# A change to a kernel

A Trainium2 kernel in raw Bass. Each change is traced through the code before it is run; then its result is given, and at the end why.

## The inputs

From the reference program:

~~~python
kernel_name = 'mk_seq_postln_d2_jaxref_r4_341c7e'
~~~

The reference program's inputs, by name, type and shape:

~~~text
L0_attn_x: float32 [4, 512, 512]
L0_attn_qk_w: float32 [512, 512]
L0_attn_vg_w: float32 [1024, 512]
L0_attn_o_w: float32 [512, 512]
L0_attn_a_w: float32 [16, 512]
L0_attn_b_w: float32 [16, 512]
L0_attn_b_bias: float32 [16]
L0_attn_beta_bias: float32 [16]
L0_attn_A_log: float32 [16]
L0_attn_dt_bias: float32 [16]
L0_attn_q_conv_w: float32 [256, 1, 4]
L0_attn_k_conv_w: float32 [256, 1, 4]
L0_attn_v_conv_w: float32 [512, 1, 4]
L0_ffn_gate_weight: float32 [8, 512]
L0_ffn_gate_up_weights: float32 [8, 704, 512]
L0_ffn_down_weights: float32 [8, 512, 352]
L0_ffn_shared_gate_up: float32 [1408, 512]
L0_ffn_shared_down: float32 [512, 704]
L1_attn_in_proj_w: float32 [2048, 512]
L1_attn_conv_w: float32 [1024, 4]
L1_attn_conv_b: float32 [1024]
L1_attn_x_proj_w: float32 [160, 1024]
L1_attn_dt_proj_w: float32 [1024, 128]
L1_attn_dt_proj_b: float32 [1024]
L1_attn_A_log: float32 [1024, 16]
L1_attn_D: float32 [1024]
L1_attn_out_proj_w: float32 [512, 1024]
L1_ffn_W_up: float32 [2048, 512]
L1_ffn_W_gate: float32 [2048, 512]
L1_ffn_W_down: float32 [512, 2048]
~~~

## The kernel

This version passes the check below. Parts that the changes do not touch are left out, as marked.

~~~python
from contextlib import ExitStack
import numpy as np
import concourse.bass as bass
from concourse import mybir
F32 = mybir.dt.float32
F32R = mybir.dt.float32r
U32 = mybir.dt.uint32
ALU = mybir.AluOpType
ACT = mybir.ActivationFunctionType
AX_X = mybir.AxisListType.X
ds = bass.ds
P = 128
B, T, D = 4, 512, 512
KT = D // P
NTOK = B * T
H, DK, DV = 16, 16, 32
CH = 16
NCH = T // CH
HG = 2
TL = HG * B
SCALE = DK ** -0.5
NQKV = 8
# ... lines 23 to 37 left out
    def link(self, ins):
        self.n += 1
        ins.then_inc(self.sem, 1)
        self.eng.wait_ge(self.sem, self.base + self.n)
STAGE = 4
def build(nc, a, out):
    ctx = ExitStack()
    with ctx:
# ... lines 46 to 75 left out
        ar = sb("arena", [P, 47104])
        def view(at, size, pat=None, **kw):
            v = ar[:, at:at + size]
            return v.rearrange(pat, **kw) if pat else v
# ... lines 80 to 92 left out
        EX = 36864
        acc = view(EX, 1024, "p (s t) -> p s t", s=2)
        qks = view(EX + 1024, 2048, "p (c t) -> p c t", c=4)
        sq = view(EX + 3072, 2048, "p (c t) -> p c t", c=4)
        gst = view(EX + 5120, 2048, "p (c t) -> p c t", c=4)
        vst = view(EX + 7168, 2048, "p (c t) -> p c t", c=4)
        rows = view(EX + 9216, 1024, "p (s t) -> p s t", s=2)
# ... lines 100 to 107 left out
        tmpA = sb("tmpA", [P, 4, 512])
        dec = sb("dec", [P, 4, TL * NCH])
        bcol, nbg, gC, dcol = (dec[:, i].rearrange("p (l c) -> p l c", l=TL) for i in range(4))
        tA = tmpA[:].rearrange("p a t -> p (a t)")
        S = tA[:, 0:512].rearrange("p (s l v) -> p s l v", s=2, l=TL)
        R = tA[:, 512:1024].rearrange("p (s l v) -> p s l v", s=2, l=TL)
        Vn = tA[:, 1024:1536].rearrange("p (s l v) -> p s l v", s=2, l=TL)
        kst = tA[:, 1536:2048].rearrange("p (g w m) -> p g w m", g=HG, w=2)
# ... lines 116 to 122 left out
        selk = const(2 * 32).rearrange("p (c h) -> p c h", c=2)
        selkT = const(2 * P).rearrange("p (c m) -> p c m", c=2)
# ... lines 125 to 130 left out
        convw = const(NQKV * 4).rearrange("p (c j) -> p c j", c=NQKV)
        hp = const(4)
        wab = const(KT * 32).rearrange("p (k m) -> p k m", k=KT)
# ... lines 134 to 137 left out
        epsc = sb("epsc", [P, 4])
# ... lines 139 to 143 left out
        negA = sb("negA", [H, 1])
        bb = sb("bb", [H, 1])
        psum = ctx.enter_context(nc.psum_tensor("psum", [P, 8, 512], F32))
        g_scr = scratch("g_scr", (B, P, 4 * T))
        v_tok = scratch("v_tok", (B, T, H * DV))
        o_fm = scratch("o_fm", (B, H * DV, T))
        m_scr = scratch("m_scr", (P, TL * T))
        t_scr = scratch("t_scr", (P, TL * T))
        names = """consts xload wload conv_mm first_ok conv_ok qs_ok g_mm g_free g_out vt_out ab_mm gt_mm gt_a gt_d
        gt_row sq_ok nrm_mm std_ok rinv_ok bc_mm bc_used ab_used dch ach pch ini kx_ok g1_mm g_ev m_out
        m_in t_out t_in v_in pt_ok kx2_ok qx_ok tx_ok ax_ok kt_mm kdx_ok ks_mm r_ok tr_mm vn_ok st_mm
        s_ok o_mm o_ok osq_ok ostd_ok og_ok ms_mm kst_ok kst_mm xl_in on2 orv y_mm x_ok ln_mean ln_c
# ... lines 156 to 161 left out
        names += [f"o_out{b}" for b in range(B)] + ["ol_in0", "ol_in1"]
        s = {n: sem(n) for n in names}
        lnsq = tmpA[:]
        lnstd = dec[:, 0:2].rearrange("p a t -> p (a t)")
# ... lines 166 to 172 stand in the diff
        gu = view(25856, 4 * GUW, "p (s w) -> p s w", s=4)
        dn = view(30464, 4 * D, "p (s w) -> p s w", s=4)
        hs = view(32512, 1024, "p (s t) -> p s t", s=2)
        hu = view(33536, 1024, "p (s t) -> p s t", s=2)
# ... lines 177 to 201 left out
        spe = tmpA[:].rearrange("p c t -> p (c t)")
# ... lines 203 to 206 left out
        tu = view(11264, 1024, "p (s t) -> p s t", s=2)
        ta = view(12288, 1024, "p (s t) -> p s t", s=2)
        bc_scr = scratch("bc_scr", (B, 2 * NS, T))
        def attn_post_sync(sp):
# ... lines 211 to 225 stand in the diff
        def ln_act(act, q):
            square_act(act, q)
            root_act(act, q)
        def square_act(act, q):
            act.wait_ge(s["ln_c"], q + 1)
            nc.scalar.activation(lnsq, x[:, :, (q % B) * T:(q % B + 1) * T], ACT.Square).then_inc(s["ln_sq"], 1)
        def root_act(act, q):
            act.wait_ge(s["ln_var"], q + 1)
            nc.scalar.activation(lnstd, psum[:, 7], ACT.Sqrt, bias=epsc[:, 1:2]).then_inc(s["ln_std"], 1)
# ... lines 235 to 237 left out
        def center_dve(dve, q):
            v = nc.vector
            xb = x[:, :, (q % B) * T:(q % B + 1) * T]
            dve.wait_ge(s["ln_mean"], q + 1)
            v.tensor_tensor(xb, xb, psum[:, 7].unsqueeze(1).broadcast_to([P, KT, T]), ALU.subtract).then_inc(s["ln_c"], 1)
        def scale_dve(dve, q):
            v = nc.vector
            xb = x[:, :, (q % B) * T:(q % B + 1) * T]
            dve.wait_ge(s["ln_std"], q + 1)
            v.reciprocal(lnrs, lnstd).then_inc(s["ln_c2"], 1)
            dve.wait_ge(s["ln_c2"], q + 1)
            v.tensor_tensor(xb, xb, lnrs.unsqueeze(1).broadcast_to([P, KT, T]), ALU.mult).then_inc(s["ln_done"], 1)
# ... lines 250 to 252 left out
        def mean_pe(pe, q):
            mm = nc.tensor.matmul
            pe.wait_ge(s["x_ok"], q + 1)
            xb = x[:, :, (q % B) * T:(q % B + 1) * T]
            for k in range(KT):
                ins = mm(psum[:, 7], onesd[:], xb[:, k], start=(k == 0), stop=(k == KT - 1))
            ins.then_inc(s["ln_mean"], 1)
        def var_pe(pe, q):
            mm = nc.tensor.matmul
            pe.wait_ge(s["ln_sq"], q + 1)
            for k in range(KT):
                ins = mm(psum[:, 7], onesd[:], lnsq[:, k], start=(k == 0), stop=(k == KT - 1))
# ... lines 265 to 286 left out
        def scan_sync(sp):
            sp.wait_ge(s["y_mm"], 2 * B)
# ... lines 289 to 336 left out
        def moe_pool(pool):
# ... lines 338 to 341 left out
            with pool.Fori(0, B * NC0 // 2) as h:
                for u in range(2):
# ... lines 344 to 346 left out
                    nc.gpsimd.tensor_tensor(hm[:, u], hs[:, u], hu[:, u], ALU.mult).then_inc(s["f_m1"], 1)
# ... lines 348 to 350 left out
                    nc.gpsimd.tensor_tensor(ha[:, u], hm[:, u], hc[:, u], ALU.mult).then_inc(s["f_act"], 1)
        def scan_pool(pool):
            for b in range(B):
                for it in range(ITS):
# ... lines 355 to 358 left out
                    for q in range(4):
                        k, j = 4 * f + q, 4 * h + 2 * (q % 2)
                        pool.wait_ge(s["red_mm"], k + 1)
                        nc.gpsimd.tensor_tensor(dB[:, q], du[:, j:j + 2],
                                                BC[:, f % 2, 0, q // 2].unsqueeze(1).broadcast_to([P, 2, T]),
                                                ALU.mult).then_inc(s["db_ok"], 1)
        def ternary_pool(pool):
            pool.sem_inc(s["t_act"], 2)
            with pool.Fori(0, B * NC1 // 2) as h:
                for u in range(2):
# ... lines 369 to 372 left out
                    nc.gpsimd.tensor_tensor(ta[:, u], ts[:, u], tu[:, u], ALU.mult).then_inc(s["t_act"], 1)
        def route_exp(act, b):
            act.wait_ge(s["rt_d"], 2 * b + 1)
            nc.scalar.activation(r_e, r_e, ACT.Exp).then_inc(s["rt_a"], 1)
# ... lines 377 to 381 left out
        def moe_act(act):
# ... lines 383 to 397 left out
            def round_x(b):
                if b >= 2:
                    act.wait_ge(s["y_mm"], B + b - 1)
# ... lines 401 to 414 left out
        def scan_act(act):
# ... lines 416 to 420 left out
            def first_tap(b, c):
# ... lines 422 to 426 left out
                nc.scalar.activation(cacc[:, c % 2], psum[:, 4 + c % 2], ACT.Identity, scale=mamc[:, c, 3:4],
                                     bias=mamc[:, c, 4:5]).then_inc(s["c_first"], 1)
# ... lines 429 to 441 left out
            def dt_in(b, c0):
                for c in (c0, c0 + 1):
                    act.wait_ge(s["dt_mm"], NDT * b + c + 1)
                    if b >= 2 and c == 0:
                        act.wait_ge(s["y_mm"], 2 * B + b - 1)
                    nc.scalar.activation(dt[:, b % 2, c], psum[:, 4 + c % 2], ACT.Identity, bias=dtb2[:, c:c + 1]).then_inc(s["dt_ok"], 1)
            def exp_half(b, h):
# ... lines 449 to 452 left out
                nc.scalar.activation(spe, spe, ACT.Exp, scale=-1.0).then_inc(s["sp_a"], 1)
            def log_half(b, h):
                act.wait_ge(s["sp_d"], 2 * b + h + 1)
                nc.scalar.activation(spu, spu, ACT.Ln).then_inc(s["sp_a"], 1)
# ... lines 457 to 528 left out
        def ternary_act(act):
# ... lines 530 to 532 left out
            for w in range(3):
                for h in range(4):
                    m = tgu[h][:, :, w] if w < 2 else tdn[h // 2][:, 4 * (h % 2):4 * (h % 2) + 4]
                    nc.scalar.activation(tg, m, ACT.Abs, accum_out=tsc[:, 4 * w + h:4 * w + h + 1]).then_inc(s["ab_ok"], 1)
# ... lines 537 to 539 left out
            def evac(n, u):
                act.wait_ge(s["t_act"], n + 1)
                act.wait_ge(s["t_g"], n + 1)
                nc.scalar.activation(ts[:, u % 2], psum[:, 4], ACT.Silu, scale=tsc[:, 15:16]).then_inc(s["t_s"], 1)
                act.wait_ge(s["t_u"], n + 1)
                nc.scalar.activation(tu[:, u % 2], psum[:, 5], ACT.Identity, scale=tsc[:, 16:17]).then_inc(s["t_up"], 1)
# ... lines 546 to 548 left out
            for b in range(B):
                act.wait_ge(s["y_mm"], 3 * B)
# ... lines 551 to 564 left out
        def route_dve(dve, b, ch):
# ... lines 566 to 571 left out
            v.tensor_tensor(r_e, r_lg, r_top[:, :, 0:1].broadcast_to([P, 4, E]), ALU.subtract).then_inc(s["rt_d"], 1)
# ... lines 573 to 581 left out
            v.tensor_tensor(r_m1, r_m0, r_inv.unsqueeze(2).broadcast_to([P, 4, E]), ALU.mult).then_inc(s["rt_d"], 1)
        def route_rest(dve, b):
# ... lines 584 to 587 left out
            v.tensor_tensor(cbl[0:E, b], psum[0:E, 6], cbh[0:E, b].bitcast(F32), ALU.subtract).then_inc(s["cl_ok"], 1)
        def residual_only(dve, q):
            xb = x[:, :, (q % B) * T:(q % B + 1) * T]
            dve.wait_ge(s["y_mm"], q + 1)
            nc.vector.tensor_tensor(xb, xb, psum[:, 0:4], ALU.add).then_inc(s["x_ok"], 1)
        def moe_dve(dve):
            v = nc.vector
            def split_gu(n, u):
# ... lines 596 to 599 left out
                v.tensor_tensor(gul[:, u % 2], gu[:, u, 0:2 * D], guh[:, u % 2, 0:2 * D].bitcast(F32),
                                ALU.subtract).then_inc(s["f_gs"], 1)
            def split_dn(n, u):
# ... lines 603 to 606 left out
                v.tensor_tensor(dnl[:, u % 2], dn[:, u], dnh[:, u % 2].bitcast(F32), ALU.subtract).then_inc(s["f_ds"], 1)
            def rest(n, u):
                dve.wait_ge(s["f_hh"], n + 1)
                v.tensor_tensor(hal[:, u % 2], ha[:, u % 2], hah[:, u % 2].bitcast(F32), ALU.subtract).then_inc(s["f_hl"], 1)
            def rest_x(b):
                dve.wait_ge(s["xh_ok"], b + 1)
                v.tensor_tensor(xl[:, b % 2], x[:, :, b * T:(b + 1) * T], xh[:, b % 2].bitcast(F32), ALU.subtract).then_inc(s["xl_ok"], 1)
# ... lines 614 to 641 left out
        def residual_dve(dve, q):
            xb = x[:, :, (q % B) * T:(q % B + 1) * T]
            dve.wait_ge(s["y_mm"], q + 1)
            nc.vector.tensor_tensor(xb, xb, psum[:, 0:4], ALU.add).then_inc(s["x_ok"], 1)
            dve.wait_ge(s["x_ok"], q + 1)
            ln_dve(dve, q)
        def scan_dve(dve):
# ... lines 649 to 661 left out
            def log1p_parts(b, h):
                dve.wait_ge(s["sp_a"], 4 * b + 2 * h + 1)
                ch.link(v.tensor_scalar(spu, spe, 1.0, None, ALU.add))
                v.scalar_tensor_tensor(out=spe, in0=spu, scalar=-1.0, in1=spe, op0=ALU.add, op1=ALU.subtract).then_inc(s["sp_d"], 1)
            def softplus(b, h):
# ... lines 667 to 670 left out
                v.scalar_tensor_tensor(out=d, in0=d, scalar=0.0, in1=spu, op0=ALU.max, op1=ALU.add).then_inc(s["sp_f"], 1)
            def times_dt(b, h):
                dve.wait_ge(s["sp_f"], 2 * b + h + 1)
                dve.wait_ge(s["c_sil"], NDT * b + 4 * h + 4)
                v.tensor_tensor(du[:, 4 * h:4 * h + 4], dt[:, b % 2, 4 * h:4 * h + 4], xs[:, b % 2, 4 * h:4 * h + 4],
                                ALU.mult).then_inc(s["du_ok"], 1)
            def scan(b, it, q):
# ... lines 678 to 680 left out
                for i in range(2):
                    v.tensor_tensor_scan(dB[:, q, i], dA[:, q % 2, i], dB[:, q, i], 0.0, ALU.mult, ALU.add).then_inc(s["sc"], 1)
                if k:
                    times_c(k - 1)
            def times_c(k):
# ... lines 686 to 689 left out
                v.tensor_tensor(dB[:, q], dB[:, q], BC[:, f % 2, 1, q // 2].unsqueeze(1).broadcast_to([P, 2, T]),
                                ALU.mult).then_inc(s["hc_ok"], 1)
            def gate(b, c):
                xc, yc = xs[:, b % 2, c], dt[:, b % 2, c]
                dve.wait_ge(s["ys_ok"], NDT * b + c + 1)
                v.scalar_tensor_tensor(out=yc, in0=xc, scalar=mamd[:, c:c + 1], in1=yc, op0=ALU.mult,
                                       op1=ALU.add).then_inc(s["y_ok"], 1)
                dve.wait_ge(s["y_ok"], NDT * b + c + 1)
                dve.wait_ge(s["z_mm"], NDT * b + c + 1)
                v.tensor_tensor(yc, yc, psum[:, 4 + c % 2], ALU.mult).then_inc(s["z_ok"], 1)
            def residual_tile(b, m):
                xb = x[:, m, b * T:(b + 1) * T]
                if m < 3:
                    dve.wait_ge(s["out_mm"], 3 * b + m + 1)
                else:
                    dve.wait_ge(s["y_mm"], 2 * B + b + 1)
                v.tensor_tensor(xb, xb, psum[:, OUT_BANK[m]], ALU.add).then_inc(s["res_ok" if m < 3 else "x_ok"], 1)
# ... lines 707 to 751 left out
        def ternary_dve(dve):
# ... lines 753 to 772 left out
            for h in range(4):
                for w in range(3):
                    quantise(w, h)
                if h == 0:
                    dve.wait_ge(s["xh_ok"], B + 1)
                    v.tensor_tensor(txl, x[:, :, 0:T], txh.bitcast(F32), ALU.subtract).then_inc(s["xl_ok"], 1)
                if h == 1:
                    scale_dve(dve, 3 * B - 1)
            def rest(n, u):
                dve.wait_ge(s["th_ok"], n + 1)
                v.tensor_tensor(tal[u], ta[:, u % 2], tah[u].bitcast(F32), ALU.subtract).then_inc(s["tl_ok"], 1)
            def residual(b):
                q = 3 * B + b
                xb = x[:, :, b * T:(b + 1) * T]
                dve.wait_ge(s["y_mm"], q + 1)
                v.scalar_tensor_tensor(out=xb, in0=psum[:, 0:4], scalar=tsc[:, 17:18], in1=xb, op0=ALU.mult,
                                       op1=ALU.add).then_inc(s["x_ok"], 1)
            for b in range(B):
                if b:
                    dve.wait_ge(s["xh_ok"], B + b + 1)
                    v.tensor_tensor(txl, x[:, :, b * T:(b + 1) * T], txh.bitcast(F32), ALU.subtract).then_inc(s["xl_ok"], 1)
# ... lines 794 to 820 left out
        def moe_pe(pe):
            mm = nc.tensor.matmul
            R = lambda v: v
            for b in range(B):
                def gate_up(n, u):
# ... lines 826 to 840 left out
                    mm(psum[:, 6], sel, cbl[0:E + 1, b], start=False, stop=True).then_inc(s["f_c"], 1)
# ... lines 842 to 871 left out
                pe.drain().then_inc(s["y_mm"], 1)
            ln_pe(pe, 2 * B - 1)
        def scan_pe(pe):
            mm = nc.tensor.matmul
# ... lines 876 to 915 left out
            def dt_tiles(b, c0):
# ... lines 917 to 920 left out
                for c in (c0, c0 + 1):
                    pe.wait_ge(s["dt_ok"], NDT * b + c + 1)
                    mm(psum[:, 4 + c % 2], dtw[:, c * P:(c + 1) * P], xdt, start=True, stop=True).then_inc(s["dt_mm"], 1)
# ... lines 924 to 938 left out
            def output(b, m, h):
# ... lines 940 to 954 left out
                if h:
                    ins.then_inc(s["cw_used"], 1)
                    pe.drain().then_inc(s["out_mm" if m < 3 else "y_mm"], 1)
# ... lines 958 to 998 left out
        def ternary_pe(pe):
            mm = nc.tensor.matmul
            pe.wait_ge(s["x_ok"], 3 * B)
            pe.wait_ge(s["ab_ok"], 12)
            mm(psum[:, 7, 0:12], onesd[:], tsc[:, 0:12], start=True, stop=True).then_inc(s["sum_mm"], 1)
# ... lines 1004 to 1006 left out
            for b in range(B):
# ... lines 1008 to 1017 left out
                for c in range(NC1):
# ... lines 1019 to 1021 left out
                    for w, done, free in ((0, "t_g", "t_s"), (1, "t_u", "t_up")):
                        pe.wait_ge(s[free], n + 1)
                        for k in range(KT):
                            wt = qgu[c // 4][:, c % 4, w, k * P:(k + 1) * P]
                            mm(psum[:, 4 + w], wt, txh[:, k], start=(k == 0), stop=False)
                            ins = mm(psum[:, 4 + w], wt, txl[:, k], start=False, stop=(k == KT - 1))
# ... lines 1028 to 1038 left out
                pe.drain().then_inc(s["y_mm"], 1)
            ln_pe(pe, 4 * B - 1)
        @block.sync
        def _(sp):
# ... lines 1043 to 1047 left out
            for b in range(B):
                sp.wait_ge(s["g_free"], 2 + 8 * b + 4)
                sp.dma_start(g_scr[b], gst.rearrange("p c t -> p (c t)")).then_inc(s["g_out"], 16)
                sp.wait_ge(s["g_free"], 2 + 8 * b + 8)
                sp.dma_start(v_tok[b].rearrange("(t p) c -> p t c", p=P), vtok).then_inc(s["vt_out"], 16)
# ... lines 1053 to 1060 left out
            sp.wait_ge(s["vt_out"], 16 * B)
            sp.wait_ge(s["pt_ok"], 1)
            for hg in range(HG):
                for h in range(8):
                    c = (hg * 8 + h) * DV
                    sp.dma_start(V16[16 * h:16 * h + 16, hg],
# ... lines 1067 to 1084 left out
        def _(pool):
            ch = Chain(pool, s["pch"])
            nc.gpsimd.memset(epsc[:, 0:1], EPS_L2).then_inc(s["ini"], 1)
            nc.gpsimd.memset(epsc[:, 1:2], EPS_LN).then_inc(s["ini"], 1)
            nc.gpsimd.memset(epsc[:, 2:3], EPS_RMS).then_inc(s["ini"], 1)
# ... lines 1090 to 1095 stand in the diff
                                        bmask.unsqueeze(1).unsqueeze(3).broadcast_to([P, TL, 8, CH]),
                                        ALU.mult).then_inc(done, 1)
            with pool.Fori(0, NCH // 2) as half:
                for u in range(2):
# ... lines 1100 to 1109 left out
            for b in range(B):
                u = b % 2
                pool.wait_ge(s[f"ol_in{u}"], 32 * (b // 2 + 1))
                nc.gpsimd.tensor_tensor(gl[:, u], gl[:, u], ot[:, u], ALU.mult).then_inc(s["og_ok"], 1)
# ... lines 1114 to 1120 left out
        def _(act):
            ch = Chain(act, s["ach"])
            act.wait_ge(s["ini"], 4)
            act.sem_inc(s["o_ok"], 2)
            act.wait_ge(s["consts"], 16)
            act.sem_inc(s["g_free"], 2)
            ch.link(nc.scalar.activation(small[0:H, 0:1], hp[0:H, 3:4], ACT.Exp))
# ... lines 1128 to 1133 stand in the diff
                        act.wait_ge(s["conv_mm"], NQKV * b + c + 1)
                        if c >= 2 or b:
# ... lines 1136 to 1149 stand in the diff
                if b:
                    act.wait_ge(s["vt_out"], 16 * b)
                for i in range(4):
# ... lines 1153 to 1176 stand in the diff
                    act.wait_ge(s["ks_mm"], c + u + 1)
                    act.wait_ge(s["o_ok"], c + u + 2)
                    nc.scalar.copy(kst, psum[:, 2 * u:2 * u + 2, 0:2 * P].rearrange("p g (w m) -> p g w m", w=2)).then_inc(s["kst_ok"], 1)
                    act.wait_ge(s["tr_mm"], c + u + 1)
                    nc.scalar.copy(Vn[:, u], psum[:, 6, 256:512].rearrange("p (l v) -> p l v", l=TL)).then_inc(s["vn_ok"], 1)
            def o_square(b):
# ... lines 1183 to 1185 left out
                nc.scalar.activation(osq, ot[:, b % 2], ACT.Square).then_inc(s["osq_ok"], 1)
            def o_root(b):
                if b:
                    act.wait_ge(s["on2"], 4 * b)
                for j in range(4):
                    act.wait_ge(s["ms_mm"], 4 * b + j + 1)
                    nc.scalar.activation(ostd[:, j], psum[:, 4 + j % 2], ACT.Sqrt, bias=epsc[:, 2:3]).then_inc(s["ostd_ok"], 1)
            o_square(0)
            o_root(0)
# ... lines 1195 to 1205 stand in the diff
            route_exp(act, B - 1)
            route_out(act, B - 1)
            if STAGE >= 2:
                moe_act(act)
            if STAGE >= 3:
                scan_act(act)
            if STAGE >= 4:
                ternary_act(act)
        @block.vector
# ... lines 1215 to 1220 stand in the diff
            dve.sem_inc(s["f_ds"], 4)
            dve.sem_inc(s["f_hl"], 2)
            dve.sem_inc(s["tl_ok"], 2)
            dve.sem_inc(s["bc_used"], 4)
            dve.sem_inc(s["ab_used"], 2)
            dve.sem_inc(s["g_ev"], 2)
            dve.sem_inc(s["kdx_ok"], 1)
            for b in range(B):
                for c in range(NQKV):
                    dve.wait_ge(s["first_ok"], NQKV * b + c + 1)
                    o = acc[:, c % 2]
                    ps = psum[:, 6 + c % 2]
                    for j in (1, 2, 3):
                        ins = v.scalar_tensor_tensor(out=o[:, j:], in0=ps[:, 0:T - j], scalar=convw[:, c, 3 - j:4 - j],
                                                     in1=o[:, j:], op0=ALU.mult, op1=ALU.add)
# ... lines 1236 to 1255 stand in the diff
                    v.scalar_tensor_tensor(out=dst, in0=qks[:, i], scalar=SCALE if i < 2 else 1.0,
                                           in1=psum[:, (i + 1) % 2], op0=ALU.mult, op1=ALU.mult).then_inc(s["bc_used"], 1)
                dve.wait_ge(s["bc_used"], 4 + 4 * (b + 1))
                for hg in range(HG):
                    l = hg * B + b
                    dve.wait_ge(s["ab_mm"], 2 * b + hg + 1)
                    pa, pb = psum[:, 2], psum[:, 3]
                    a0, a1, gm, t3 = (tmpA[:, i] for i in range(4))
                    ch.link(v.tensor_tensor(a0, pa, smask, ALU.mult))
                    ch.link(v.tensor_tensor(a1, pa, a0, ALU.subtract))
                    ch.link(v.tensor_tensor_scan(LT[:, l], a0, delta, 0.0, ALU.mult, ALU.add))
                    ch.link(v.tensor_tensor_scan(gm, a0, a1, 0.0, ALU.mult, ALU.add))
                    ch.link(v.tensor_tensor(QT[:, l], KQ[:, 1, l], gm, ALU.mult))
                    ch.link(v.tensor_tensor(t3, gm, delta, ALU.mult))
                    c3 = "p (c i) -> p c i"
                    ch.link(v.tensor_reduce(nbg[:, l], t3.rearrange(c3, i=CH), AX_X, ALU.add))
                    ch.link(v.tensor_tensor(t3, pb, delta, ALU.mult))
                    ch.link(v.tensor_reduce(bcol[:, l], t3.rearrange(c3, i=CH), AX_X, ALU.add))
                    ch.link(v.scalar_tensor_tensor(out=nbg[:, l], in0=nbg[:, l], scalar=-1.0, in1=bcol[:, l],
                                                   op0=ALU.mult, op1=ALU.mult))
                    ch.link(v.tensor_tensor(LTB[:, l], LT[:, l], delta, ALU.subtract))
                    ch.link(v.tensor_copy(gC[:, l], gm.rearrange(c3, i=CH)[:, :, CH - 1]))
                    ch.link(v.tensor_copy(dcol[:, l], LT[:, l].rearrange(c3, i=CH)[:, :, CH - 1]))
                    v.tensor_tensor(LTB[:, l], LTB[:, l], pb, ALU.mult).then_inc(s["ab_used"], 1)
            dve.wait_ge(s["ab_used"], 2 + 2 * B)
            with dve.Fori(0, NCH // 2) as half:
                for u in range(2):
# ... lines 1283 to 1285 left out
                    v.tensor_tensor(MT[:, :, ds((c + u) * CH, CH)], g[:, :, 0:CH], LTB[:, :, ds((c + u) * CH, CH)], ALU.mult)
                    v.tensor_tensor(AT[:, :, ds((c + u) * CH, CH)], g[:, :, CH:2 * CH], LT[:, :, ds((c + u) * CH, CH)],
                                    ALU.mult).then_inc(s["g_ev"], 1)
            dve.wait_ge(s["g_out"], 16 * B)
            dve.wait_ge(s["vt_out"], 16 * B)
            ch.link(v.tensor_copy(PT, dl16.unsqueeze(2).broadcast_to([P, CH, 2 * TL, CH])))
            dve.wait_ge(s["m_in"], 128)
            for i in range(1, CH):
                t = ptmp[:, 0:2 * TL * i * i].rearrange("p (l j m) -> p l j m", l=2 * TL, j=i)
                ch.link(v.tensor_tensor(t, PT[:, 0:i, :, 0:i].rearrange("p j l m -> p l j m"),
                                        PM[:, 0:i, :, i].rearrange("p m l -> p l m").unsqueeze(2).broadcast_to([P, 2 * TL, i, i]),
                                        ALU.mult))
                ch.link(v.tensor_reduce(PT[:, 0:i, :, i].rearrange("p j l -> p l j"), t, AX_X, ALU.add, negate=True))
            dve.sem_inc(s["pt_ok"], 1)
            dve.wait_ge(s["v_in"], 256)
            ch.link(v.tensor_tensor(V, V, bcol.unsqueeze(3).broadcast_to([P, TL, NCH, DV]), ALU.mult))
            dve.wait_ge(s["t_in"], 16)
            def expand(dst, src, i, done):
                v.tensor_tensor(dst.rearrange("p l (h j) -> p l h j", h=8),
                                src[:, :, ds(i * CH, CH)].unsqueeze(2).broadcast_to([P, TL, 8, CH]),
                                bmask.unsqueeze(1).unsqueeze(3).broadcast_to([P, TL, 8, CH]), ALU.mult).then_inc(done, 1)
            v.memset(S[:, 0], 0.0).then_inc(s["s_ok"], 1)
            with dve.Fori(0, NCH // 2) as half:
                for u in range(2):
# ... lines 1310 to 1316 left out
                    v.tensor_tensor(R[:, u], p1, nbg[:, :, ds(i, 1)].broadcast_to([P, TL, DV]), ALU.mult).then_inc(s["dvx"], 1)
                    dve.wait_ge(s["dvx"], 2 * i + 1)
                    v.tensor_tensor(R[:, u], R[:, u], V[:, :, ds(i, 1), :].rearrange("p l o v -> p l (o v)"), ALU.add).then_inc(s["r_ok"], 1)
                    dve.wait_ge(s["kt_mm"], 2 + i + 1)
                    v.tensor_tensor(KDX[:, u], psum[:, 4:6].rearrange("p s (l m) -> p (s l) m", m=P),
                                    dcol[:, :, ds(i, 1)].broadcast_to([P, TL, P]), ALU.mult).then_inc(s["kdx_ok"], 1)
                    dve.wait_ge(s["s_ok"], i + 1)
                    v.tensor_tensor(S[:, 1 - u], S[:, u], gC[:, :, ds(i, 1)].broadcast_to([P, TL, DV]), ALU.mult).then_inc(s["dvx"], 1)
                    dve.wait_ge(s["dvx"], 2 * i + 2)
                    dve.wait_ge(s["st_mm"], i + 1)
                    v.tensor_tensor(S[:, 1 - u], S[:, 1 - u], psum[:, 7, 0:256].rearrange("p (l v) -> p l v", l=TL),
                                    ALU.add).then_inc(s["s_ok"], 1)
                    dve.wait_ge(s["o_mm"], 2 + i + 1)
                    v.tensor_tensor(O[:, :, :, ds(i * CH, CH)], kst[:, :, 1].rearrange("p g (h i) -> p g h i", h=8),
# ... lines 1331 to 1352 stand in the diff
            route_dve(dve, B - 1, ch)
            route_rest(dve, B - 1)
            if STAGE >= 2:
                moe_dve(dve)
# ... lines 1357 to 1361 left out
        def _(pe):
            mm = nc.tensor.matmul
# ... lines 1364 to 1374 left out
            for b in range(B):
                pe.wait_ge(s["xload"], 64)
                xb = xin[:, :, b * T:(b + 1) * T]
                def proj(c, bank, done):
# ... lines 1379 to 1419 stand in the diff
                    pe.wait_ge(s["kx_ok"], c + u + 1)
                    pe.wait_ge(s["g_ev"], c + u + 1)
                    for l in range(TL):
                        ins = mm(psum[:, u, l * 32:(l + 1) * 32], KX[:, u, l], KQ[:, :, l, ds((c + u) * CH, CH)], start=True, stop=True)
                    ins.then_inc(s["g1_mm"], 1)
            with pe.Fori(0, NCH // 2) as half:
                for u in range(2):
# ... lines 1427 to 1432 left out
                    for l in range(TL):
                        q = DV * (l % B)
                        ins = mm(psum[q:q + DV, 2 * u + l // B, 0:2 * P], S[:, u, l], KQX[:, u, l].rearrange("p w m -> p (w m)"),
# ... lines 1436 to 1445 left out
                    for g in range(HG):
# ... lines 1447 to 1451 left out
                    for l in range(TL):
                        ins = mm(psum[:, 6, 256 + l * DV:256 + (l + 1) * DV], TX[:, u, l], R[:, u, l], start=True, stop=True)
# ... lines 1454 to 1456 left out
                    for l in range(TL):
                        ins = mm(psum[:, 7, l * DV:(l + 1) * DV], KDX[:, u, l], Vn[:, u, l], start=True, stop=True)
                    ins.then_inc(s["st_mm"], 1)
                    pe.wait_ge(s["ax_ok"], i + 1)
                    for l in range(TL):
                        q = DV * (l % B)
                        ins = mm(psum[q:q + DV, 6, l // B * P:(l // B + 1) * P], Vn[:, u, l], AX_[:, u, l], start=True, stop=True)
                    ins.then_inc(s["o_mm"], 1)
            def mean_squares(b):
                pe.wait_ge(s["osq_ok"], b + 1)
                if b == 0:
                    pe.wait_ge(s["kdx_ok"], 1 + NCH)
                for j in range(4):
                    if 4 * b + j >= 2:
                        pe.wait_ge(s["ostd_ok"], 4 * b + j - 1)
# ... lines 1472 to 1490 stand in the diff
            logits_pe(pe, B - 1)
            weights_pe(pe, B - 1)
            if STAGE >= 2:
# ... lines 1494 to 1498 left out
def kernel(**inp):
# ... lines 1500 to 1512 left out
    selk = np.zeros((P, 2, 32), f)
    selkT = np.zeros((P, 2, P), f)
    for c in range(2):
        for h in range(8):
            selk[16 * h:16 * h + 16, c, 8 * c + h] = 1
            for r in (0, 32):
                selkT[r + 8 * c + h, c, 16 * h:16 * h + 16] = 1
# ... lines 1520 to 1526 left out
    convw = conv.reshape(NQKV, P, 4).transpose(1, 0, 2)
    hp = np.zeros((P, 4), f)
    for i, n in enumerate(("L0_attn_dt_bias", "L0_attn_b_bias", "L0_attn_beta_bias", "L0_attn_A_log")):
        hp[:H, i] = g[n]
# ... lines 1531 to 1534 left out
    cst = np.concatenate([flat(np.ascontiguousarray(v)) for v in (
        np.eye(P, dtype=f), selk, selkT, bones, delta, smask, bmask, dl16, iota8, convw, hp,
        lhs(np.concatenate([g["L0_attn_a_w"], g["L0_attn_b_w"]])), lhs(g["L0_ffn_gate_weight"]), mamc, mamd, malog)], axis=1)
    arrays = {
# ... lines 1539 to 1541 left out
        "wo": lhs(g["L0_attn_o_w"]),
# ... lines 1543 to 1586 left out
~~~

## The check

Each version is built for the chip and then run in the instruction-level simulator with its race detector on. The run must end, and the outputs must be finite and agree with the reference within bounds. A version can fail by a data race, a semaphore race, a deadlock, NaN or inf, wrong values, a read of memory that it has not written, or a refusal by the build. The simulator fills memory that was never written with NaN and refuses most reads of bytes that still belong to an earlier tile.

## Change 1, to the kernel above

~~~diff
--- before.py
+++ after.py
@@ -166,7 +166,6 @@
         lnrs = dec[:, 2:4].rearrange("p a t -> p (a t)")
         ot = view(37888, 4096, "p (s k t) -> p s k t", s=2, k=KT)
         gl = view(41984, 4096, "p (s k t) -> p s k t", s=2, k=KT)
-        on = view(32512, 2048, "p (k t) -> p k t", k=KT)
         osq = view(34560, 2048, "p (k t) -> p k t", k=KT)
         ostd = view(20480, 2048, "p (k t) -> p k t", k=KT)
         wo = view(23808, 2048, "p (k m) -> p k m", k=KT)
@@ -211,15 +210,16 @@
             for b in range(B):
                 sp.dma_start(o_fm[b].rearrange("(g v) t -> v g t", v=DV),
                              O[DV * b:DV * b + DV].rearrange("p g h t -> p (g h) t")).then_inc(s[f"o_out{b}"], 16)
-            sp.dma_start(x, a["x"]).then_inc(s["xl_in"], 16)
-            sp.dma_start(wo, a["wo"]).then_inc(s["xl_in"], 16)
             for b in range(B):
                 u = b % 2
                 if b >= 2:
-                    sp.wait_ge(s["on2"], 4 * (b - 1))
+                    sp.wait_ge(s["y_mm"], b - 1)
                 sp.wait_ge(s[f"o_out{b}"], 16)
                 sp.dma_start(ot[:, u], o_fm[b].rearrange("(k p) t -> p k t", p=P)).then_inc(s[f"ol_in{u}"], 16)
                 sp.dma_start(gl[:, u].rearrange("p k t -> p (k t)"), g_scr[b]).then_inc(s[f"ol_in{u}"], 16)
+                if b == 0:
+                    sp.dma_start(wo, a["wo"]).then_inc(s["xl_in"], 16)
+                    sp.dma_start(x, a["x"]).then_inc(s["xl_in"], 16)
             if STAGE == 1:
                 sp.wait_ge(s["ln_done"], B)
                 sp.dma_start(out, x).then_inc(s["out_done"], 16)
@@ -1090,6 +1090,9 @@
             nc.gpsimd.memset(onesd[:], 1.0 / D).then_inc(s["ini"], 1)
             pool.wait_ge(s["consts"], 16)
             pool.wait_ge(s["bc_used"], 4 + 4 * B)
+            pool.wait_ge(s["qs_ok"], NQKV * B)
+            pool.wait_ge(s["g_out"], 16 * B)
+            pool.wait_ge(s["vt_out"], 16 * B)
             def expand(dst, src, i, done):
                 nc.gpsimd.tensor_tensor(dst.rearrange("p l (h j) -> p l h j", h=8),
                                         src[:, :, ds(i * CH, CH)].unsqueeze(2).broadcast_to([P, TL, 8, CH]),
@@ -1128,6 +1131,7 @@
             ch.link(nc.scalar.mul(negA[:], small[0:H, 0:1], -1.0))
             ch.link(nc.scalar.activation(bb[:], hp[0:H, 1:2], ACT.Identity, bias=hp[0:H, 2:3]))
             rw = rows[0:H]
+            gt = [gst[0:H, i] for i in range(4)]
             for b in range(B):
                 for c in range(NQKV + 1):
                     if c < NQKV:
@@ -1136,14 +1140,35 @@
                             act.wait_ge(s["qs_ok"], NQKV * b + c - 1)
                         nc.scalar.activation(acc[:, c % 2], psum[:, 6 + c % 2], ACT.Identity,
                                              scale=convw[:, c, 3:4]).then_inc(s["first_ok"], 1)
+                    if c == 2:
+                        act.wait_ge(s["gt_mm"], b + 1)
+                        if b:
+                            act.wait_ge(s["g_out"], 16 * b)
+                            act.wait_ge(s["ab_mm"], 2 * b)
+                        ch.link(nc.scalar.activation(rw[:, 1], psum[0:H, 3], ACT.Sigmoid, bias=bb[:]))
+                        ch.link(nc.scalar.activation(gt[0], psum[0:H, 2], ACT.Identity, bias=hp[0:H, 0:1]))
+                        ch.link(nc.scalar.activation(gt[1], gt[0], ACT.Abs))
+                        nc.scalar.activation(gt[1], gt[1], ACT.Exp, scale=-1.0).then_inc(s["gt_a"], 1)
+                    if c == 3:
+                        act.wait_ge(s["gt_d"], 2 * b + 1)
+                        nc.scalar.activation(gt[3], gt[2], ACT.Ln).then_inc(s["gt_a"], 1)
                     if c:
                         if c == 1 and b:
                             act.wait_ge(s["bc_used"], 4 + 4 * b)
                         act.wait_ge(s["conv_ok"], 2 + NQKV * b + c)
                         dst = qks[:, c - 1] if c <= 4 else vst[:, c - 5]
                         nc.scalar.activation(dst, acc[:, (c - 1) % 2], ACT.Silu).then_inc(s["qs_ok"], 1)
-                if b:
-                    act.wait_ge(s["g_out"], 16 * b)
+                    if c == 4:
+                        act.wait_ge(s["qs_ok"], NQKV * b + 4)
+                        nc.scalar.activation(sq, qks, ACT.Square).then_inc(s["sq_ok"], 1)
+                    if c == 5:
+                        act.wait_ge(s["gt_d"], 2 * b + 2)
+                        nc.scalar.activation(rw[:, 0], gt[0], ACT.Exp, scale=negA[:]).then_inc(s["gt_row"], 1)
+                    if c == 6:
+                        act.wait_ge(s["nrm_mm"], b + 1)
+                        if b:
+                            act.wait_ge(s["ab_used"], 2 + 2 * b)
+                        nc.scalar.activation(tmpA[0:64, 3], psum[0:64, 0], ACT.Sqrt, bias=epsc[0:64, 0:1]).then_inc(s["std_ok"], 1)
                 for i in range(4):
                     act.wait_ge(s["g_mm"], 8 * b + i + 1)
                     nc.scalar.activation(gst[:, i], psum[:, 4 + i % 2], ACT.Silu).then_inc(s["g_free"], 1)
@@ -1153,24 +1178,6 @@
                     act.wait_ge(s["g_mm"], 8 * b + 4 + i + 1)
                     nc.scalar.copy(vtok[:, :, i * P:(i + 1) * P],
                                    psum[:, 4 + i % 2].rearrange("p (t c) -> p t c", t=4)).then_inc(s["g_free"], 1)
-                act.wait_ge(s["qs_ok"], NQKV * (b + 1))
-                nc.scalar.activation(sq, qks, ACT.Square).then_inc(s["sq_ok"], 1)
-                act.wait_ge(s["gt_mm"], b + 1)
-                if b:
-                    act.wait_ge(s["ab_mm"], 2 * b)
-                t0, t1 = tmpA[0:H, 0], tmpA[0:H, 1]
-                if b:
-                    act.wait_ge(s["ab_used"], 2 + 2 * b)
-                ch.link(nc.scalar.activation(rw[:, 1], psum[0:H, 3], ACT.Sigmoid, bias=bb[:]))
-                ch.link(nc.scalar.activation(t0, psum[0:H, 2], ACT.Identity, bias=hp[0:H, 0:1]))
-                ch.link(nc.scalar.activation(t1, t0, ACT.Abs))
-                nc.scalar.activation(t1, t1, ACT.Exp, scale=-1.0).then_inc(s["gt_a"], 1)
-                act.wait_ge(s["gt_d"], 2 * b + 1)
-                nc.scalar.activation(tmpA[0:H, 3], tmpA[0:H, 2], ACT.Ln).then_inc(s["gt_a"], 1)
-                act.wait_ge(s["gt_d"], 2 * b + 2)
-                nc.scalar.activation(rw[:, 0], t0, ACT.Exp, scale=negA[:]).then_inc(s["gt_row"], 1)
-                act.wait_ge(s["nrm_mm"], b + 1)
-                nc.scalar.activation(tmpA[0:64, 3], psum[0:64, 0], ACT.Sqrt, bias=epsc[0:64, 0:1]).then_inc(s["std_ok"], 1)
             with act.Fori(0, NCH // 2) as half:
                 for u in range(2):
                     c = 2 * half
@@ -1195,11 +1202,10 @@
             for b in range(B):
                 if b + 1 < B:
                     o_square(b + 1)
+                    o_root(b + 1)
                 if b:
                     route_exp(act, b - 1)
                 square_act(act, b)
-                if b + 1 < B:
-                    o_root(b + 1)
                 if b:
                     route_out(act, b - 1)
                 root_act(act, b)
@@ -1215,6 +1221,7 @@
         def _(dve):
             ch = Chain(dve, s["dch"])
             v = nc.vector
+            gt = [gst[0:H, i] for i in range(4)]
             dve.wait_ge(s["consts"], 16)
             dve.sem_inc(s["conv_ok"], 2)
             dve.sem_inc(s["f_gs"], 4)
@@ -1236,20 +1243,20 @@
                         if j < 3:
                             ch.link(ins)
                     ins.then_inc(s["conv_ok"], 1)
-                e, uu, ln = tmpA[0:H, 1], tmpA[0:H, 2], tmpA[0:H, 3]
-                dve.wait_ge(s["gt_a"], 2 * b + 1)
-                if b:
-                    dve.wait_ge(s["rinv_ok"], b)
-                v.tensor_scalar(uu, e, 1.0, None, ALU.add).then_inc(s["gt_d"], 1)
-                dve.wait_ge(s["gt_d"], 2 * b + 1)
-                ch.link(v.scalar_tensor_tensor(out=e, in0=uu, scalar=-1.0, in1=e, op0=ALU.add, op1=ALU.subtract))
-                dve.wait_ge(s["gt_a"], 2 * b + 2)
-                ch.link(v.tensor_tensor(ln, ln, e, ALU.subtract))
-                v.scalar_tensor_tensor(out=tmpA[0:H, 0], in0=tmpA[0:H, 0], scalar=0.0, in1=ln, op0=ALU.max,
-                                       op1=ALU.add).then_inc(s["gt_d"], 1)
-                ch.link(v.tensor_scalar(rows[0:H, 1], rows[0:H, 1], 2.0, None, ALU.mult))
-                dve.wait_ge(s["std_ok"], b + 1)
-                v.reciprocal(tmpA[0:64, 2], tmpA[0:64, 3]).then_inc(s["rinv_ok"], 1)
+                    if c == 1:
+                        dve.wait_ge(s["gt_a"], 2 * b + 1)
+                        v.tensor_scalar(gt[2], gt[1], 1.0, None, ALU.add).then_inc(s["gt_d"], 1)
+                        dve.wait_ge(s["gt_d"], 2 * b + 1)
+                        ch.link(v.scalar_tensor_tensor(out=gt[1], in0=gt[2], scalar=-1.0, in1=gt[1], op0=ALU.add, op1=ALU.subtract))
+                    if c == 2:
+                        dve.wait_ge(s["gt_a"], 2 * b + 2)
+                        ch.link(v.tensor_tensor(gt[3], gt[3], gt[1], ALU.subtract))
+                        v.scalar_tensor_tensor(out=gt[0], in0=gt[0], scalar=0.0, in1=gt[3], op0=ALU.max,
+                                               op1=ALU.add).then_inc(s["gt_d"], 1)
+                        ch.link(v.tensor_scalar(rows[0:H, 1], rows[0:H, 1], 2.0, None, ALU.mult))
+                    if c == 5:
+                        dve.wait_ge(s["std_ok"], b + 1)
+                        v.reciprocal(tmpA[0:64, 2], tmpA[0:64, 3]).then_inc(s["rinv_ok"], 1)
                 for i in range(4):
                     dve.wait_ge(s["bc_mm"], 4 * b + i + 1)
                     dst = KQ[:, 1 - i // 2, (i % 2) * B + b]
@@ -1331,22 +1338,21 @@
                                     psum[:, 6, 0:256].rearrange("p (g h i) -> p g h i", g=HG, h=8), ALU.add).then_inc(s["o_ok"], 1)
             def gated(b):
                 dve.wait_ge(s["og_ok"], b + 1)
-                if b:
-                    dve.wait_ge(s["y_mm"], b)
                 for j in range(4):
                     dve.wait_ge(s["ostd_ok"], 4 * b + j + 1)
                     v.reciprocal(ostd[:, j], ostd[:, j]).then_inc(s["orv"], 1)
                     dve.wait_ge(s["orv"], 4 * b + j + 1)
-                    v.tensor_tensor(on[:, j], ostd[:, j], gl[:, b % 2, j], ALU.mult).then_inc(s["on2"], 1)
+                    v.tensor_tensor(ot[:, b % 2, j], ostd[:, j], gl[:, b % 2, j], ALU.mult).then_inc(s["on2"], 1)
             gated(0)
-            dve.wait_ge(s["xl_in"], 32)
-            for b in range(B):
+            for b in range(B):
+                if b + 1 < B:
+                    gated(b + 1)
+                if b == 0:
+                    dve.wait_ge(s["xl_in"], 32)
                 residual_only(dve, b)
                 if b:
                     route_dve(dve, b - 1, ch)
                 center_dve(dve, b)
-                if b + 1 < B:
-                    gated(b + 1)
                 if b:
                     route_rest(dve, b - 1)
                 scale_dve(dve, b)
@@ -1379,41 +1385,46 @@
                     for k in range(KT):
                         ins = mm(psum[:, bank], wproj[:, c, k], xb[:, k], start=(k == 0), stop=(k == KT - 1))
                     ins.then_inc(done, 1)
+                def spread(hg):
+                    if hg == 0:
+                        pe.wait_ge(s["gt_row"], b + 1)
+                    else:
+                        pe.wait_ge(s["ab_used"], 2 + 2 * b + 1)
+                    mm(psum[:, 2], selkT[0:H, hg], rows[0:H, 0], start=True, stop=True)
+                    mm(psum[:, 3], selkT[0:H, hg], rows[0:H, 1], start=True, stop=True).then_inc(s["ab_mm"], 1)
                 for c in range(NQKV):
                     pe.wait_ge(s["conv_ok"], NQKV * b + c + 1)
                     proj(c, 6 + c % 2, s["conv_mm"])
+                    if c == 1:
+                        pe.wait_ge(s["ab_used"], 2 + 2 * b)
+                        for w in range(2):
+                            for k in range(KT):
+                                ins = mm(psum[0:H, 2 + w], wab[:, k, w * H:(w + 1) * H], xb[:, k], start=(k == 0), stop=(k == KT - 1))
+                        ins.then_inc(s["gt_mm"], 1)
+                    if c == 5:
+                        pe.wait_ge(s["sq_ok"], b + 1)
+                        pe.wait_ge(s["bc_used"], 4 + 4 * b)
+                        for i in range(4):
+                            ins = mm(psum[32 * (i // 2):32 * (i // 2) + 32, 0], selk[:, i % 2], sq[:, i], start=(i % 2 == 0), stop=(i % 2 == 1))
+                        ins.then_inc(s["nrm_mm"], 1)
+                pe.wait_ge(s["rinv_ok"], b + 1)
+                for i in range(4):
+                    if i >= 2:
+                        pe.wait_ge(s["bc_used"], 4 + 4 * b + i - 1)
+                    r = 32 * (i // 2)
+                    mm(psum[:, (i + 1) % 2], selkT[r:r + 32, i % 2], tmpA[r:r + 32, 2], start=True, stop=True).then_inc(s["bc_mm"], 1)
+                spread(0)
                 for i in range(4):
                     pe.wait_ge(s["g_free"], 8 * b + i + 1)
                     proj(NQKV + i, 4 + i % 2, s["g_mm"])
-                pe.wait_ge(s["ab_used"], 2 + 2 * b)
-                for w in range(2):
-                    for k in range(KT):
-                        ins = mm(psum[0:H, 2 + w], wab[:, k, w * H:(w + 1) * H], xb[:, k], start=(k == 0), stop=(k == KT - 1))
-                ins.then_inc(s["gt_mm"], 1)
+                    if i == 2:
+                        spread(1)
                 for i in range(4):
                     pe.wait_ge(s["g_free"], 8 * b + 4 + i + 1)
                     pe.wait_ge(s["qs_ok"], NQKV * b + 4 + i + 1)
                     for t in range(KT):
                         ins = nc.tensor.transpose(psum[:, 4 + i % 2, t * P:(t + 1) * P], vst[:, i, t * P:(t + 1) * P], ident)
                     ins.then_inc(s["g_mm"], 1)
-                pe.wait_ge(s["sq_ok"], b + 1)
-                pe.wait_ge(s["bc_used"], 4 + 4 * b)
-                for i in range(4):
-                    ins = mm(psum[32 * (i // 2):32 * (i // 2) + 32, 0], selk[:, i % 2], sq[:, i], start=(i % 2 == 0), stop=(i % 2 == 1))
-                ins.then_inc(s["nrm_mm"], 1)
-                pe.wait_ge(s["rinv_ok"], b + 1)
-                for i in range(4):
-                    if i >= 2:
-                        pe.wait_ge(s["bc_used"], 4 + 4 * b + i - 1)
-                    r = 32 * (i // 2)
-                    mm(psum[:, (i + 1) % 2], selkT[r:r + 32, i % 2], tmpA[r:r + 32, 2], start=True, stop=True).then_inc(s["bc_mm"], 1)
-                pe.wait_ge(s["gt_row"], b + 1)
-                pe.wait_ge(s["bc_used"], 4 + 4 * (b + 1))
-                for hg in range(HG):
-                    if hg:
-                        pe.wait_ge(s["ab_used"], 2 + 2 * b + 1)
-                    mm(psum[:, 2], selkT[0:H, hg], rows[0:H, 0], start=True, stop=True)
-                    mm(psum[:, 3], selkT[0:H, hg], rows[0:H, 1], start=True, stop=True).then_inc(s["ab_mm"], 1)
             with pe.Fori(0, NCH // 2) as half:
                 for u in range(2):
                     c = 2 * half
@@ -1472,19 +1483,19 @@
                     mm(psum[:, 4 + j % 2], bones, osq[:, j], start=True, stop=True).then_inc(s["ms_mm"], 1)
             mean_squares(0)
             for b in range(B):
+                if b + 1 < B:
+                    mean_squares(b + 1)
                 pe.wait_ge(s["on2"], 4 * (b + 1))
                 pe.wait_ge(s["xl_in"], 32)
                 if b:
                     pe.wait_ge(s["x_ok"], b)
                 for m in range(KT):
                     for k in range(KT):
-                        ins = mm(psum[:, m], wo[:, k, m * P:(m + 1) * P], on[:, k], start=(k == 0), stop=(k == KT - 1))
+                        ins = mm(psum[:, m], wo[:, k, m * P:(m + 1) * P], ot[:, b % 2, k], start=(k == 0), stop=(k == KT - 1))
                 ins.then_inc(s["y_mm"], 1)
                 if b:
                     logits_pe(pe, b - 1)
                 mean_pe(pe, b)
-                if b + 1 < B:
-                    mean_squares(b + 1)
                 if b:
                     weights_pe(pe, b - 1)
                 var_pe(pe, b)
~~~

### Trace

1. Hunks in order.
 - `on` (arena 32512..34560) is dropped.
 - SP: `wo` and `x` load after the b=0 `ot`/`gl` loads. The slot wait becomes `y_mm >= b-1`.
 - Pool: three new waits, on `qs_ok`, `g_out` and `vt_out`.
 - ACT: the gate rows move from tmpA to `gt` = gst[0:16, i], and gate, Square and Sqrt work moves inside the conv loop. In the tail, `o_root(b+1)` comes before `square_act(b)`.
 - DVE: gate steps at c=1 and c=2, reciprocal at c=5. `gated` writes `ot` in place and `gated(b+1)` runs first in the loop.
 - PE: `gt_mm` at c=1, `nrm_mm` at c=5, then bc, `spread(0)`, the g projections with `spread(1)`, then the transposes. `mean_squares(b+1)` comes before y.

2. Conv loop, b=0: is there a cycle? `conv_ok` starts at 2, so proj c needs c-1 convs done. PE c=1 issues `gt_mm` once `ab_used >= 2` (seeded). ACT c=2 issues its first tap (proj 2 needs conv 0), then waits `gt_mm`, then gives `gt_a`=1. DVE c=1 finishes conv 1, takes `gt_a`=1 and gives `gt_d`=1. ACT c=3 needs proj 3 (convs 0 and 1 done, counted before the gate wait), then `gt_d`=1, and gives `gt_a`=2. DVE c=2 has its first tap from ACT c=2 already, takes `gt_a`=2 and gives `gt_d`=2. ACT c=5 takes that and gives `gt_row`. No cycle here.

3. The c=4..6 part. ACT at c=4 has issued four Silus, so `qs_ok >= 4` is reachable and Square gives `sq_ok`. PE c=5 takes it after proj 5 and gives `nrm_mm`. Proj 6 needs five convs. DVE conv 5 increments `conv_ok` before its `std_ok` wait, so ACT c=6 gets `conv_ok >= 8` for its Silu and then `nrm_mm`, and gives `std_ok`. Proj 7 needs six convs, all counted. DVE then gives `rinv_ok` and continues. The chain resolves.

4. Later trips, b=1 and b=3. PE c=1 waits `ab_used >= 2+2b`, both head groups of b-1. Those need `spread(1)`, issued after g projection i=2, which needs `g_free >= 8(b-1)+3`, the first gst Silu. ACT reaches that after its conv loop, and DVE has left its own. `spread(1)` waits for the first group's `ab_used`, which DVE supplies after its four `bc_used`. That order holds on all trips.

5. Are the `gt` bytes free? For b>0 ACT waits `act.wait_ge(s["g_out"], 16 * b)` before writing gt[0]. SP issues DMA b only after ACT's later `g_free`, so no other DMA's increments can fill that count. DVE writes gt[2], gt[1], gt[3] and gt[0] between `gt_a` and `gt_d`. The gst Silu over gt[0] follows the ACT Exp, and also waits `g_mm`, issued by PE after `spread(0)` waited `gt_row`. Reads and writes are ordered even across that engine pair.

6. `spread(0)` lost `bc_used >= 4+4(b+1)`. Can it read rows[0:H,1] before DVE's doubling? It waits `gt_row`, which only follows `gt_d`, and the doubling comes after that increment. But PE has just executed `pe.wait_ge(s["rinv_ok"], b + 1)`, and DVE's reciprocal follows the linked doubling. So rows are doubled. The next Sigmoid write waits `ab_mm >= 2b`, both spreads of b-1.

7. PSUM banks 2 and 3: ACT's Sigmoid and Identity reads are linked before `gt_row`, so `spread(0)` writes later; `gt_mm` of the next b waits `ab_used`. Bank 0: `nrm_mm` waits `bc_used >= 4+4b`; bc writes come after `rinv_ok`, hence after ACT's Sqrt read. The Trainium skill's PSUM page forbids two engines in one bank and quadrant at once; these waits prevent it.

8. tmpA: ACT's Sqrt into tmpA[0:64,3] waits `ab_used >= 2+2b`, so b-1's t3 uses are done. tmpA[.,2] is read by bc matmuls, and DVE's gm write follows all `bc_used`. `sq` is rewritten after ACT waited the previous `nrm_mm`; `qks` waits `bc_used` at c=1.

9. Pool's `bc_used` used to follow every projection and transpose; now it precedes them. The new waits cover that: `g_out` 64 implies all gst projections, `vt_out` 64 implies transposes and vtok copies, and `qs_ok` 32 implies acc and vst writes. Destinations of `expand` are left out. PE's first Fori waits `kx_ok`, so banks 4 and 5 are also quiet before the recurrence.

10. `ot` in place. Pool's read ends at `og_ok`; ACT's Square read precedes `osq_ok`, `ms_mm` and `ostd_ok`. DVE waits `og_ok` and `ostd_ok`, so both reads are over. PE reads `ot[:, b % 2, k]` after `on2 >= 4(b+1)`. Reload of the slot for b=2 waits `y_mm >= 1`, which is y(0), and for b=3 `y_mm >= 2`. gl is covered too, since y(b-2) followed `on2`. `ot` is F32 in SBUF, legal as a moving operand like `on`.

11. b=0: ACT root(1), after square(1), needs `on2 >= 4` from `gated(0)`; PE `mean_squares(1)` gives `ms_mm`; DVE `gated(1)` finishes; y(0) needs `on2` 4; `residual_only(0)` takes `y_mm` 1. b=1: the ot load needs `y_mm` 1, already given; y(1) needs `on2` 8 from `gated(1)` and `x_ok` 1. The last trip has no b+1. `route_exp(b-1)` on ACT comes after `o_root(b+1)`, which needs only `gated(b)`. No cycle.

12. `mean_squares(b+1)` leaves ACT reads of banks 4 and 5 pending while `logits_pe(b-1)` runs. The body of `logits_pe` is left out, so its bank and waits cannot be checked; the printed `route_rest` reads bank 6, y uses 0 to 3 and LN uses 7.

13. `xl_in` totals 32 with both DMAs, and DVE and PE wait the full 32. The later x load only moves a write later. `ot` now lives until y(3); DVE and ACT pass y(3) before starting the MoE part.

14. No printed line fails. The riskiest new access is `spread(0)` reading the doubled rows, closed by the `rinv_ok` wait just before it. What remains open is the unseen bank of `logits_pe`. The forecast is a pass.

Verdict before the run: it passes the check (chance of passing: 80 in 100).

### Result

The version passed the check.

## Why change 1 passed

A near version failed with a data race:

~~~text
RaceCondition: Single-core race (core 0)
WRITE(arena) without proper synchronization with prior op READ(arena) which is Activation instruction #122, but this WRITE is only synchronized with Activation instructions through #121.
Prior Instruction I-1749 : ACT Activation wait:S[conv_ok]>=33 out=[dt.float32@arena_set+45056:[[47104, 128], [1, 512]]] in=[dt.float32@arena_set+36864:[[47104, 128], [1, 512]], 0, 1, 0] func=ActivationFunctionType.Silu  update:S[qs_ok]++1
[cut]
~~~

From that version to this one:

~~~diff
--- before.py
+++ after.py
@@ -1091,4 +1091,7 @@
             pool.wait_ge(s["consts"], 16)
             pool.wait_ge(s["bc_used"], 4 + 4 * B)
+            pool.wait_ge(s["qs_ok"], NQKV * B)
+            pool.wait_ge(s["g_out"], 16 * B)
+            pool.wait_ge(s["vt_out"], 16 * B)
             def expand(dst, src, i, done):
                 nc.gpsimd.tensor_tensor(dst.rearrange("p l (h j) -> p l h j", h=8),
~~~

The change lets the Pool engine leave `pool.wait_ge(s["bc_used"], 4 + 4 * B)` earlier than before. The four `bc_mm` matmuls used to follow every projection and transpose of their batch. Now they are issued before `spread(0)`, the g projections and the transposes, so the `bc_used` count no longer shows that ACT has finished with the staging views in the arena.

The line that counts the Silus directly is `pool.wait_ge(s["qs_ok"], NQKV * B)`: 32 increments, one per Silu of the conv loop. The runs do not test the three waits apart. `g_out` and `vt_out` at 64 cover the DMAs out of `gst` and `vtok`, and the transposes that read `vst`.

The near version lacks exactly these three waits. Its message names an ACT Silu that reads arena+36864, which is `acc[:, 0]`, writes +45056 and waits `conv_ok>=33`. With 2 seeded, 33 = 2 + 24 + 7, so b=3, c=7: the input is `acc[:, 6 % 2]` and the output `vst[:, 2]` (36864 + 7168 + 1024 = 45056). Its `qs_ok` reaches 31, which the wait for 32 covers.

The part of the message shown does not print the writer; it is likely Pool's first `expand`, whose destination views are left out. The rule, that a write must be synchronised with an earlier read by another engine, comes from the message.

On a chip. No chip run of this version is shown, and a pass in the simulator leaves that open.

The trace in hindsight. The forecast was right. Step 9 decided it: it saw that `bc_used` no longer follows the projections and transposes, and closed the gap with the three new waits. The near run confirms that gap; step 14 ranked `spread(0)` as riskiest instead, which no failing run shown tests.

Step 10's "ACT's Square read precedes `osq_ok`", step 6's `rinv_ok` order and step 5's `g_out` count recompute correctly from the printed lines. Two statements are too wide. Step 9's "now it precedes them" holds for the g projections and the transposes only: the eight conv projections of a batch still come before its `bc_mm`. Step 11's "which needs only `gated(b)`" leaves out the `ms_mm` waits in `o_root`. Neither changes the forecast.

Step 12 left the bank of `logits_pe` open, and step 9 the destinations of `expand`; both rest on left-out lines. The pass settles `logits_pe` for the simulator only.

To carry over. When work is moved earlier on one engine, recheck each wait elsewhere that used its semaphore as proof that other work had ended. For arena bytes that are reused, list every last reader and writer, and match each to a wait that counts it or implies it, or to an explicit drain.
